# A change to a kernel

A Trainium2 kernel in Tile for eight cores. Each change is traced through the code before it is run; then its result is given, and at the end why.

## The inputs

From the reference program:

~~~python
kernel_name = 'mk_xattn_ffn_d1_seqx_r4_38bf6c'
~~~

The reference program's inputs, by name, type and shape, before any split over the cores:

~~~text
x: bfloat16 [4, 1024, 256]
ctx_1024: bfloat16 [4, 154, 256]
L0_xattn_Wq: bfloat16 [256, 256]
L0_xattn_Wk: bfloat16 [256, 256]
L0_xattn_Wv: bfloat16 [256, 256]
L0_xattn_Wp: bfloat16 [256, 256]
L0_xattn_bp: bfloat16 [256]
L0_xattn_ln_g: bfloat16 [16]
L0_xattn_ln_b: bfloat16 [16]
L0_ffn_W_gate_router: bfloat16 [256, 8]
L0_ffn_expert_bias: bfloat16 [8]
L0_ffn_Wg: bfloat16 [8, 256, 192]
L0_ffn_Wu: bfloat16 [8, 256, 192]
L0_ffn_Wd: bfloat16 [8, 192, 256]
L0_ffn_Wg_s: bfloat16 [256, 192]
L0_ffn_Wu_s: bfloat16 [256, 192]
L0_ffn_Wd_s: bfloat16 [192, 256]
~~~

## The kernel

This version passes the check below.

~~~python
import contextlib
import numpy as np
from concourse import mybir
import concourse.bass as bass
from concourse.libnrt import PhysicalAddress, get_dma_mask_from_physical, logical_to_physical_core_id
F16 = mybir.dt.float16
BF = mybir.dt.bfloat16
F32 = mybir.dt.float32
I32 = mybir.dt.int32
A = mybir.ActivationFunctionType
OP = mybir.AluOpType
AX = mybir.AxisListType
NK = 154
NR = NK - 128
H = 256
GU = 768
WE = GU + 512
def input_shard_spec():
    return {
        "x": (("core_a", "core_b"), "hbm", None),
        "ctx_1024": (("core_a", "core_b"), None, None),
    }
def _constants():
    c = {}
    eye = np.eye(128)
    blk = np.kron(np.eye(8), np.ones((16, 16))) / 16.0
    p = np.arange(128)
    c["ident"] = eye
    c["center"] = eye - blk
    c["quad"] = (p[:, None] // 32 == np.arange(4)[None, :]).astype(np.float64)
    c["par"] = ((p[:, None] // 16) % 2 == np.arange(2)[None, :]).astype(np.float64)
    c["one"] = (p[:, None] % 32 == 16 - 16 * np.arange(2)[None, :]).astype(np.float64)
    c["desc"] = np.tile(8.0 - np.arange(8), (128, 1))
    c["blk"] = blk
    c["ones"] = np.ones((128, 128))
    onesm = np.zeros((128, 2, 32))
    onesr = np.zeros((128, 2, 128))
    for q in range(2):
        onesm[:, q, 16 * q : 16 * q + 16] = 1
        for j in range(4):
            onesr[32 * j : 32 * j + NR, q, 32 * j + 16 * q : 32 * j + 16 * q + 16] = 1
    c["onesm"] = onesm.reshape(128, 64)
    c["onesr"] = onesr.reshape(128, 256)
    off, parts, o = {}, [], 0
    for k, v in c.items():
        off[k] = (o, v.shape[1])
        o += v.shape[1]
        parts.append(v)
    return np.concatenate(parts, 1).astype(np.float16), off
def kernel(tc, ins, outs):
    nc = tc.nc
    ctab, coff = _constants()
    cdram = nc.inline_tensor(ctab, name="ctab")
    x_d = ins["x"][0]
    ctx_d = ins["ctx_1024"][0]
    g = lambda n: ins["L0_" + n]
    PE, ACT, DVE, POOL = nc.tensor, nc.scalar, nc.vector, nc.gpsimd
    E = mybir.EngineType
    with contextlib.ExitStack() as held:
        sb = held.enter_context(tc.sbuf_pool(name="sb", bufs=1))
        ps = held.enter_context(tc.psum_pool(name="ps", bufs=1))
        T = lambda shape, dt, name: sb.tile(shape, dt, name=name)
        R = lambda shape, dt, name, bufs=2: sb.tile(shape, dt, name=name, tag=name, bufs=bufs)
        big = [ps.tile([128, 2, 512], F32, name=f"big{i}") for i in range(2)]
        one = [ps.tile([128, 512], F32, name=f"one{i}") for i in range(4)]
        turns = {"big": 0, "m": 0}
        banks = lambda i: (big[i][:, 0, :], big[i][:, 1, :]) if i < 2 else ((one[2][:], one[3][:]), (one[0][:], one[3][:]))[i - 2]
        def nextbig():
            turns["big"] += 1
            return big[turns["big"] % 2]
        def nextm():
            turns["m"] += 1
            return one[2 + turns["m"] % 2]
        w3 = lambda t, n: t[:].rearrange("p (a b) -> p a b", b=n)
        cst = T([128, ctab.shape[1]], F16, "cst")
        def C(name, lo=0, hi=None):
            o, w = coff[name]
            return cst[:, o + lo : o + (w if hi is None else hi)]
        x = T([128, 4, 256], BF, "x")
        cx = T([77, 2, 256], BF, "cx")
        wq = T([128, 2, 256], BF, "wq")
        wk = T([128, 2, 256], BF, "wk")
        wv = T([128, 2, 256], BF, "wv")
        wp = T([128, 2, 256], BF, "wp")
        gb = T([128, 2], BF, "gb")
        gr = T([1, 32], BF, "gr")
        bp = T([128, 256], BF, "bp")
        wr = T([128, 2, 8], BF, "wr")
        eb = T([128, 8], BF, "eb")
        we = T([128, 9, WE], BF, "we")
        wgu = we[:, :, 0:GU].rearrange("p e (c f) -> p e c f", c=2)
        wd = we[:, :, GU:WE].rearrange("p e (c f) -> p e c f", c=2)
        w2 = lambda n: g(n)[:].rearrange("(c p) d -> p c d", p=128)
        ks = lambda w: w.rearrange("(c p) f -> p c f", p=128)
        s1 = coff["blk"][0]
        xd = x_d.rearrange("(h p t) d -> p h t d", h=2, t=2)
        nc.sync.dma_start(out=cst[:, :s1], in_=cdram[:, :s1])
        nc.scalar.dma_start(out=wq[:], in_=w2("xattn_Wq"))
        nc.gpsimd.dma_start(out=cx[:], in_=ctx_d[:, :].rearrange("(p k) d -> p k d", k=2))
        nc.sync.dma_start(out=x[:, 0:2, :], in_=xd[:, 0])
        nc.scalar.dma_start(out=wk[:], in_=w2("xattn_Wk"))
        nc.sync.dma_start(out=x[:, 2:4, :], in_=xd[:, 1])
        nc.sync.dma_start(out=gr[:, 0:16], in_=g("xattn_ln_g")[:].unsqueeze(0))
        nc.sync.dma_start(out=gr[:, 16:32], in_=g("xattn_ln_b")[:].unsqueeze(0))
        ACT.preload_act_table_set("natural_log_exp_and_others")
        with nc.allow_non_contiguous_dma(reason="16 layer-norm scales, one per partition"):
            nc.gpsimd.dma_start(
                out=gb[:, 0:1], in_=g("xattn_ln_g")[:].unsqueeze(0).unsqueeze(2).broadcast_to([8, 16, 1])
            )
            nc.gpsimd.dma_start(
                out=gb[:, 1:2], in_=g("xattn_ln_b")[:].unsqueeze(0).unsqueeze(2).broadcast_to([8, 16, 1])
            )
        nc.sync.dma_start(out=cst[:, s1:], in_=cdram[:, s1:])
        nc.sync.dma_start(out=wv[:], in_=w2("xattn_Wv"))
        nc.sync.dma_start(out=wp[:], in_=w2("xattn_Wp"))
        nc.sync.dma_start(out=bp[:], in_=g("xattn_bp")[:].partition_broadcast(128))
        nc.sync.dma_start(out=wr[:], in_=ks(g("ffn_W_gate_router")[:]))
        nc.sync.dma_start(out=eb[:], in_=g("ffn_expert_bias")[:].partition_broadcast(128))
        nc.sync.dma_start(out=wgu[:, 8, :, 0:192], in_=ks(g("ffn_Wg_s")[:]))
        nc.sync.dma_start(out=wgu[:, 8, :, 192:256], in_=ks(g("ffn_Wu_s")[:, 128:192]))
        nc.sync.dma_start(out=wgu[:, 8, :, 256:384], in_=ks(g("ffn_Wu_s")[:, 0:128]))
        nc.sync.dma_start(out=wd[:, 8, 0, :], in_=g("ffn_Wd_s")[0:128, :])
        nc.sync.dma_start(out=wd[0:64, 8, 1, :], in_=g("ffn_Wd_s")[128:192, :])
        for e in range(8):
            nc.sync.dma_start(out=wgu[:, e, :, 0:192], in_=ks(g("ffn_Wg")[e]))
            nc.sync.dma_start(out=wgu[:, e, :, 192:256], in_=ks(g("ffn_Wu")[e][:, 128:192]))
            nc.sync.dma_start(out=wgu[:, e, :, 256:384], in_=ks(g("ffn_Wu")[e][:, 0:128]))
        nc.sync.dma_start(out=wd[:, 0:8, 0, :], in_=g("ffn_Wd")[:, 0:128, :].rearrange("e p d -> p e d"))
        nc.sync.dma_start(out=wd[0:64, 0:8, 1, :], in_=g("ffn_Wd")[:, 128:192, :].rearrange("e p d -> p e d"))
        pid = nc.sync.partition_id()
        warm = T([128, 512], F16, "warm")
        DVE.memset(warm[:], 0.0)
        def keep_warm(n, bank=None, experts=None):
            for e in experts or [None] * n:
                rhs = warm[:] if e is None else we[:, 0:8, e : e + 64]
                PE.matmul(bank or big[0][:, 1, :], warm[:, 0:128], rhs, start=True, stop=True)
        keep_warm(5)
        eps = T([128, 1], F32, "eps")
        DVE.memset(eps[:], 1e-5)
        mhalf = T([128, 2], F32, "mhalf")
        DVE.memset(mhalf[:], -0.5)
        ctxT = T([128, 2, 160], BF, "ctxT")
        krem = T([128, 2, 2, 4, 32], F16, "krem")
        vm = T([128, 2, 8, 2, 16], F16, "vm")
        vr = T([128, 2, 2, 4, 2, 16], F16, "vr")
        h1s, h0s, sgs = (
            [[T([128, w], F16, f"{n}_{h}{i}") for i in range(3)] for h in range(2)]
            for n, w in (("h1", H), ("h0", H), ("sg", 512))
        )
        yss = [T([128, 256], F32, f"ys_{i}") for i in range(2)]
        for t in (ctxT, krem, vm, vr, *h1s[0], *h1s[1]):
            DVE.memset(t[:], 0.0)
        ident, center, quad, desc = C("ident"), C("center"), C("quad"), C("desc")
        msk = T([128, 2, 2], F32, "msk_par")
        gq = T([128, 2, 2], F32, "gq")
        bk = T([128, 2], F32, "bk")
        ebf = T([128, 8], F32, "ebf")
        def turn(src, mat, name, copy, dt=F16):
            dst = T([128, 2, 256], dt, name)
            pt = w3(nextm(), 256)
            for cc in range(2):
                for oc in range(2):
                    PE.matmul(
                        pt[:, cc, oc * 128 : oc * 128 + 128], src[:, oc, cc * 128 : cc * 128 + 128], mat,
                        start=True, stop=True,
                    )
            copy(dst[:], pt)
            return dst
        stx = T([128, 4, 6], F32, "stx")
        mvx = T([128, 4, 2], F32, "mvx")
        evx = T([128, 4, 1], BF, "evx")
        xT = T([128, 2, 2, H], F16, "xT")
        px = big[1][:].rearrange("p h (c t) -> p h c t", c=2)
        qh = [T([128, 2, 2, H], F16, f"qh{h}") for h in range(2)]
        qn = [T([128, 2, H], F16, f"qn{h}") for h in range(2)]
        ql = [T([128, 2, H], F32, f"ql{h}") for h in range(2)]
        qr = [T([128, 2, H], F32, f"qr{h}") for h in range(2)]
        qsq = [T([128, 2, H], BF, f"qsq{h}") for h in range(2)]
        xc = T([128, 4, 256], F16, "xc")
        def turn_x(h):
            for t in range(2):
                for cc in range(2):
                    PE.matmul(
                        big[1][:, h, cc * H + t * 128 : cc * H + t * 128 + 128],
                        xc[:, 2 * h + t, cc * 128 : cc * 128 + 128], ident, start=True, stop=True,
                    )
        def xstats(h):
            ts, hs = (2 * h, 2 * h + 1), slice(2 * h, 2 * h + 2)
            for t in ts:
                DVE.bn_stats(stx[:, t, :], x[:, t, :])
            for t in ts:
                DVE.bn_aggr(mvx[:, t, :], stx[:, t, :])
            for t in ts:
                DVE.tensor_scalar(xc[:, t, :], x[:, t, :], mvx[:, t, 0:1], None, OP.subtract)
            POOL.tensor_scalar(evx[:, hs], mvx[:, hs, 1:2], 1e-5, 1e-5, OP.add, OP.mult)
        def q_matmul(h, pq, ocs=range(2)):
            for oc in ocs:
                for cc in range(2):
                    PE.matmul(
                        pq[:, oc, :], wqT[:, cc, oc * 128 : oc * 128 + 128], xT[:, h, cc, :],
                        start=(cc == 0), stop=(cc == 1),
                    )
        def q_eps(h, pqv):
            for t in range(2):
                PE.matmul(
                    pqv[:, :, t * 128 : t * 128 + 128], evx[:, 2 * h + t, :].broadcast_to([128, 128]),
                    ident.unsqueeze(1).broadcast_to([128, 2, 128]), start=(t == 0), stop=False, skip_group_check=True,
                )
        def q_var(h, pqv, c=slice(0, 2)):
            PE.matmul(pqv[:, c], C("blk"), qsq[h][:, c], start=False, stop=True, skip_group_check=True)
        def q_norm(h, c, pq):
            DVE.tensor_tensor(qn[h][:, c], pq[:, c], qr[h][:, c], OP.mult)
        def q_scale(h, c):
            for par in range(2):
                gp, bp_ = gq[:, 0, par : par + 1], gq[:, 1, par : par + 1]
                (DVE, POOL)[par].tensor_scalar(qh[h][:, par, c], qn[h][:, c], gp, bp_, OP.mult, OP.add)
        gsq = T([1, 32], F32, "gsq")
        lim = T([1, 4], F32, "lim")
        unsafe = T([1, 1], I32, "unsafe")
        ksq = T([128, 2, 160], BF, "ksq")
        kl = T([128, 2, 160], F32, "kl")
        kr = T([128, 2, 160], F32, "kr")
        kn = T([128, 2, 160], F16, "kn")
        kp = T([128, 2, 2, 160], F16, "kp")
        half = lambda t: w3(t, H)
        pq0, pqv0, pq1, pqv1 = half(one[0]), half(one[1]), half(one[3]), half(one[1])
        pk = one[2][:, 0:320].rearrange("p (a b) -> p a b", b=160)
        pkv = one[3][:, 0:320].rearrange("p (a b) -> p a b", b=160)
        ptc = one[1][:, 0:308].rearrange("p (c k m) -> p c k m", c=2, k=2)
        wvT = T([128, 2, 256], BF, "wvT")
        wpT = T([128, 2, 256], BF, "wpT")
        ctxR = T([128, 2, 4, 32], BF, "ctxR")
        pv, pvr = one[2][:, 0:256], one[2][:, 256:512]
        def turn_w(src, bank):
            pt = w3(bank, 256)
            for cc in range(2):
                for oc in range(2):
                    PE.matmul(
                        pt[:, cc, oc * 128 : oc * 128 + 128], src[:, oc, cc * 128 : cc * 128 + 128], ident,
                        start=True, stop=True,
                    )
            return pt
        held.enter_context(tc.manual_schedule(engines={E.PE, E.Activation, E.DVE, E.Pool}))
        POOL.tensor_copy(msk[:, 0, :], C("par"))
        POOL.tensor_copy(msk[:, 1, :], C("one"))
        for i in range(2):
            POOL.tensor_tensor(gq[:, i, :], msk[:, 0, :], gb[:, i : i + 1].broadcast_to([128, 2]), OP.mult)
        turns["m"] = 0
        wqT = turn(wq, center, "wqT", ACT.copy)
        keep_warm(1)
        wkT = turn(wk, center, "wkT", ACT.copy)
        xstats(0)
        for cc in range(2):
            for kc in range(2):
                PE.matmul(
                    ptc[:, cc, kc, :], cx[:, kc, cc * 128 : cc * 128 + 128], ident[0:77, 0:77],
                    start=True, stop=True,
                )
        DVE.tensor_copy(ctxT[:, :, 0:NK], ptc.rearrange("p c k m -> p c (k m)"))
        POOL.tensor_copy(ctxR[:], ctxT[:, :, 128:160].unsqueeze(2).broadcast_to([128, 2, 4, 32]))
        turn_x(0)
        ACT.copy(xT[:, 0], px[:, 0])
        for oc in range(2):
            for cc in range(2):
                PE.matmul(
                    pk[:, oc, :], wkT[:, cc, oc * 128 : oc * 128 + 128], ctxT[:, cc, :],
                    start=(cc == 0), stop=(cc == 1),
                )
        ACT.activation(ksq[:], pk, A.Square)
        keep_warm(1)
        xstats(1)
        q_matmul(0, pq0, [0])
        ACT.activation(qsq[0][:, 0], pq0[:, 0], A.Square)
        PE.matmul(pkv, C("blk"), ksq[:], start=True, stop=True)
        ACT.activation(kl[:], pkv, A.Ln, bias=eps[:])
        q_eps(0, pqv0)
        turn_x(1)
        q_var(0, pqv0, 0)
        ACT.activation(ql[0][:, 0], pqv0[:, 0], A.Ln)
        q_matmul(0, pq0, [1])
        ACT.activation(kr[:, 0], kl[:, 0], A.Exp, scale=-0.5)
        ACT.activation(qr[0][:, 0], ql[0][:, 0], A.Exp, scale=-0.5)
        DVE.tensor_tensor(gsq[:], gr[:], gr[:], OP.mult)
        POOL.tensor_tensor(bk[:], gq[:, 1, :], msk[:, 1, :], OP.add)
        DVE.tensor_reduce(lim[:, 0:1], gsq[:, 0:16], AX.X, OP.max)
        DVE.tensor_reduce(lim[:, 1:2], gsq[:, 16:32], AX.X, OP.add)
        DVE.tensor_copy(xT[:, 1], px[:, 1])
        POOL.tensor_scalar(lim[:, 2:3], lim[:, 0:1], 16.0, lim[:, 1:2], OP.mult, OP.add)
        POOL.tensor_scalar(lim[:, 3:4], lim[:, 2:3], 75.0, None, OP.is_le)
        POOL.tensor_scalar(unsafe[:], lim[:, 3:4], -1.0, 1.0, OP.mult, OP.add)
        def k_norm(c):
            DVE.tensor_tensor(kn[:, c], pk[:, c], kr[:, c], OP.mult)
        def k_scale(c):
            for par in range(2):
                (DVE, POOL)[par].tensor_scalar(
                    kp[:, par, c], kn[:, c], gq[:, 0, par : par + 1], bk[:, par : par + 1], OP.mult, OP.add
                )
        k_norm(0)
        q_norm(0, 0, pq0)
        ACT.activation(kr[:, 1], kl[:, 1], A.Exp, scale=-0.5)
        ACT.activation(qsq[0][:, 1], pq0[:, 1], A.Square)
        k_scale(0)
        q_matmul(1, pq1)
        ACT.activation(qsq[1][:], pq1, A.Square)
        pwv = turn_w(wv, big[0][:, 0, :])
        keep_warm(1, big[0][:, 1, :])
        q_var(0, pqv0, 1)
        ACT.activation(ql[0][:, 1], pqv0[:, 1], A.Ln)
        q_scale(0, 0)
        flag = nc.values_load(
            unsafe[0:1, 0:1], engines=[E.PE, E.DVE], min_val=0, max_val=1,
            skip_runtime_bounds_check_because="a comparison's result",
        )
        def keys_rest(c):
            for par in range(2):
                POOL.tensor_tensor(
                    krem[:, par, c, :, 0:NR],
                    kp[:, par, c, 128:NK].unsqueeze(1).broadcast_to([128, 4, NR]),
                    quad.unsqueeze(2).broadcast_to([128, 4, NR]),
                    OP.mult,
                )
        mneg = T([128, 4, 2, 16], F16, "mneg")
        mx = T([128, 4], F32, "mx")
        def shift(h, cs):
            with tc.If(flag > 0):
                for t in range(2):
                    for c in cs:
                        for par in range(2):
                            DVE.memset(mneg[:], 0.0)
                            for jj in range(2):
                                s = big[1][:, 1, :]
                                for u in range(2):
                                    r = slice(64 * jj + 32 * u, 64 * jj + 32 * u + 32)
                                    PE.matmul(
                                        s[:, u * H : u * H + NK], qh[h][r, par, c, t * 128 : t * 128 + 128],
                                        kp[r, par, c, 0:NK], start=True, stop=True,
                                    )
                                DVE.tensor_reduce(
                                    mx[:, 2 * jj : 2 * jj + 2], s.rearrange("p (a b) -> p a b", b=H)[:, :, 0:NK], AX.X, OP.max
                                )
                            DVE.tensor_scalar(mneg[:, :, 1 - par, 0], mx[:], -1.0, None, OP.mult)
                            PE.matmul(big[1][:, 1, 0:128], mneg[:], ident, start=True, stop=True)
                            qs = qh[h][:, par, c, t * 128 : t * 128 + 128]
                            DVE.tensor_tensor(qs, big[1][:, 1, 0:128], qs, OP.add)
        x2 = T([128, 4, 256], F32, "x2")
        hT = T([128, 2, 2, H], F16, "hT")
        po, psm = [one[c][:, 0:H] for c in range(2)], [one[c][:, H : 2 * H] for c in range(2)]
        rs = [T([128, 2, H], F32, f"rs{h}") for h in range(2)]
        oT = [T([128, 2, H], F16, f"oT{h}") for h in range(2)]
        def scores(h, c, jj):
            s = one[2] if jj == 2 else nextbig()
            if jj == 2:
                p = R([128, 1, 2 * H], BF, "pr_", 3)
                for par in range(2):
                    PE.matmul(
                        s[:, par * H : par * H + H], krem[:, par, c], qh[h][:, par, c, :], start=True, stop=True
                    )
                ACT.activation(p[:, 0, :], s[:], A.Exp, scale=0.5)
            else:
                p = R([128, 2, 2 * H], BF, "p", 6)
                for par in range(2):
                    for u in range(2):
                        j = 2 * jj + u
                        r = slice(32 * j, 32 * j + 32)
                        PE.matmul(
                            s[:, u, par * H : par * H + H], kp[r, par, c, 0:128], qh[h][r, par, c, :],
                            start=True, stop=True,
                        )
                ACT.activation(p[:], s[:], A.Exp, scale=0.5)
            return p
        def values(c, pa, pb):
            for dst, w in ((psm, "onesm"), (po, None)):
                for par in range(2):
                    for j in range(4):
                        r = slice(32 * j, 32 * j + 32)
                        lw = vm[:, par, 4 * c + j] if w is None else C("onesm", 32 * par, 32 * par + 32)
                        PE.matmul(
                            dst[c][r, :], lw, (pa, pb)[j // 2][:, j % 2, par * H : par * H + H],
                            start=(dst is psm and par == 0), stop=False, skip_group_check=True,
                            tile_position=(0, 32 * j),
                        )
        def values_rest(c, p):
            for dst, w in ((psm, "onesr"), (po, None)):
                for par in range(2):
                    lw = vr[:, par, c] if w is None else C("onesr", 128 * par, 128 * par + 128)
                    PE.matmul(
                        dst[c], lw, p[:, 0, par * H : par * H + H], start=False, stop=(par == 1),
                        skip_group_check=True,
                    )
        def normalise(h, c):
            if (h, c) == (0, 0):
                DVE.reciprocal(rs[h][:, c, :], psm[c])
            else:
                ls = T([128, H], F32, f"ls{h}{c}")
                ACT.activation(ls[:], psm[c], A.Ln)
                ACT.activation(rs[h][:, c, :], ls[:], A.Exp, scale=-1.0)
        def weigh(h, c):
            DVE.tensor_tensor(oT[h][:, c, :], po[c], rs[h][:, c, :], OP.mult)
        def place_v():
            v4 = pv.rearrange("p (cj q d) -> p cj q d", q=2, d=16)
            vr5 = pvr.rearrange("p (c j q d) -> p c j q d", c=2, j=4, q=2)
            for par in range(2):
                DVE.tensor_copy(vm[:, par, :, par, :], v4[:, :, par, :])
            for c in range(2):
                for par in range(2):
                    DVE.tensor_tensor(
                        vr[:, par, c, :, par, :], vr5[:, c, :, par, :], quad.unsqueeze(2).broadcast_to([128, 4, 16]),
                        OP.mult,
                    )
        wts = T([128, 4, 8], F32, "wts")
        slw = T([128, 4, 8], F32, "slw")
        lst = [T([1, 16], I32, f"lst{h}") for h in range(2)]
        xb = T([128, 4, 256], F16, "xb")
        def bias_x(h):
            hs = slice(2 * h, 2 * h + 2)
            POOL.tensor_tensor(xb[:, hs, :], x[:, hs, :], bp[:].unsqueeze(1).broadcast_to([128, 2, 256]), OP.add)
        def proj_x(h, py):
            PE.matmul(py, ident, xb[:, 2 * h : 2 * h + 2, :], start=True, stop=False, skip_group_check=True)
        def proj(h, py, c):
            for t in range(2):
                PE.matmul(
                    py[:, t, :], oT[h][:, c, t * 128 : t * 128 + 128], wpT[:, c, :], start=False, stop=(c == 1),
                    skip_group_check=True,
                )
        B = lambda name, h, shape=(128, 2, 8), dt=F32: T(list(shape), dt, f"{name}{h}")
        st = [B("st", h, (128, 2, 6)) for h in range(2)]
        mv = [B("mv", h, (128, 2, 2)) for h in range(2)]
        rstd = [B("rstd", h, (128, 2, 1)) for h in range(2)]
        hh = [B("hh", h, (128, 2, 256), F16) for h in range(2)]
        nb = [B("nb", h, (128, 2, 1)) for h in range(2)]
        z, rz, sc, bs, top, mk = ([B(n, h) for h in range(2)] for n in ("z", "rz", "sc", "bs", "top", "mk"))
        act = [B("act", h, dt=F16) for h in range(2)]
        ws = [B("ws", h, (128, 2, 1)) for h in range(2)]
        key, srt = ([B(n, h, (128, 8)) for h in range(2)] for n in ("key", "srt"))
        eq = [B("eq", h, (128, 8, 8)) for h in range(2)]
        pw = [B("pw", h, (128, 2, 8, 8)) for h in range(2)]
        def norm_stats(h, py, t):
            DVE.bn_stats(st[h][:, t, :], py[:, t, :])
        def norm_scale(h):
            for t in range(2):
                DVE.bn_aggr(mv[h][:, t, :], st[h][:, t, :])
            DVE.tensor_scalar_add(rstd[h][:], mv[h][:, :, 1:2], 1e-5)
            POOL.tensor_tensor(rstd[h][:], rstd[h][:], mhalf[:].unsqueeze(2), OP.pow)
        def norm_apply(h, py, t, on_act):
            if not on_act:
                DVE.tensor_scalar(
                    hh[h][:, t, :], py[:, t, :], mv[h][:, t, 0:1], rstd[h][:, t, :], OP.subtract, OP.mult
                )
            else:
                DVE.scalar_tensor_tensor(nb[h][:, t, :], mv[h][:, t, 0:1], -1.0, rstd[h][:, t, :], OP.mult, OP.mult)
                ACT.activation(hh[h][:, t, :], py[:, t, :], A.Identity, bias=nb[h][:, t, :], scale=rstd[h][:, t, :])
        def norm_turn(h, bank):
            ph = bank.bitcast(F16)[:, 0:512].rearrange("p (c t) -> p c t", c=2)
            for t in range(2):
                for cc in range(2):
                    PE.transpose(ph[:, cc, t * 128 : t * 128 + 128], hh[h][:, t, cc * 128 : cc * 128 + 128], ident)
            (DVE.tensor_copy, ACT.copy)[h](hT[:, h], ph)
        def route_scores(h, bank):
            pr = bank[:, 0:16].rearrange("p (t e) -> p t e", t=2)
            for t in range(2):
                for cc in range(2):
                    PE.matmul(
                        pr[:, t, :], hT[:, h, cc, t * 128 : t * 128 + 128], wr[:, cc, :],
                        start=(t == 0 and cc == 0), stop=(cc == 1), skip_group_check=True,
                    )
            if h == 0:
                ACT.activation(sc[h][:], pr, A.Exp, scale=-1.0)
            else:
                DVE.tensor_scalar(z[h][:], pr, 1e-6, -80.0, OP.add, OP.max)
                ACT.activation(sc[h][:], z[h][:], A.Silu)
                DVE.reciprocal(rz[h][:], z[h][:])
        def pick_scores(h):
            if h == 0:
                DVE.tensor_scalar(rz[h][:], sc[h][:], 1e35, 1.0, OP.min, OP.add)
                DVE.reciprocal(sc[h][:], rz[h][:])
            else:
                DVE.tensor_tensor(sc[h][:], sc[h][:], rz[h][:], OP.mult)
        def pick_bias(h):
            DVE.tensor_tensor(bs[h][:], sc[h][:], ebf[:].unsqueeze(1).broadcast_to([128, 2, 8]), OP.add)
        def pick_max(h):
            for t in range(2):
                DVE.max(top[h][:, t, :], bs[h][:, t, :])
        def pick_two(h):
            DVE.tensor_tensor(act[h][:], bs[h][:], top[h][:, :, 1:2].broadcast_to([128, 2, 8]), OP.is_ge)
        def route_pick(h):
            pick_scores(h)
            pick_bias(h)
            pick_max(h)
            pick_two(h)
        def route_count(h, bank):
            pc = bank[:, 256:264]
            for t in range(2):
                PE.matmul(pc, C("ones"), act[h][:, t, :], start=(t == 0), stop=(t == 1))
            POOL.tensor_tensor(mk[h][:], act[h][:], sc[h][:], OP.mult)
            return pc
        def list_key(h, pc):
            DVE.scalar_tensor_tensor(key[h][:], pc, 0.5, desc, OP.is_gt, OP.mult)
        def list_sort(h):
            DVE.max(srt[h][:], key[h][:])
        def list_offsets(h):
            DVE.tensor_scalar(lst[h][:, 0:8], srt[h][0:1, :], -float(WE), 8.0 * WE, OP.mult, OP.add)
        def route_list(h, pc):
            list_key(h, pc)
            list_sort(h)
            list_offsets(h)
        def route_weights(h):
            hs = slice(2 * h, 2 * h + 2)
            DVE.tensor_reduce(ws[h][:], mk[h][:], AX.X, OP.add)
            DVE.tensor_scalar_add(ws[h][:], ws[h][:], 1e-20)
            DVE.reciprocal(ws[h][:], ws[h][:])
            POOL.tensor_tensor(wts[:, hs, :], mk[h][:], ws[h][:].broadcast_to([128, 2, 8]), OP.mult)
            DVE.tensor_tensor(
                eq[h][:], srt[h][:].unsqueeze(2).broadcast_to([128, 8, 8]),
                desc.unsqueeze(1).broadcast_to([128, 8, 8]), OP.is_equal,
            )
            for t in range(2):
                POOL.tensor_tensor(
                    pw[h][:, t], eq[h][:], wts[:, 2 * h + t, :].unsqueeze(1).broadcast_to([128, 8, 8]), OP.mult
                )
        def route_slots(h):
            DVE.tensor_reduce(slw[:, 2 * h : 2 * h + 2, :], pw[h][:], AX.X, OP.add)
        mine = T([128, 4, 256], BF, "mine")
        nh, ny, nd = [0, 0], [0], [1]
        def gate_up(h, off, gu, mid=None):
            x, y = banks(gu)
            for m in range(3):
                for cc in range(2):
                    lo = cc * 384 + m * 128
                    lw = wgu[:, 8, cc, m * 128 : m * 128 + 128] if off is None else flat[:, bass.ds(off, WE)][:, lo : lo + 128]
                    PE.matmul(
                        (x, x, y)[m][:, (m % 2) * H : (m % 2) * H + H], lw, hT[:, h, cc, :],
                        start=(cc == 0), stop=(cc == 1), skip_group_check=True,
                    )
                if m == 1 and mid:
                    mid()
            i = nh[h] % 3
            nh[h] += 1
            ACT.activation(sgs[h][i][:], x, A.Silu)
            return off, x, y, sgs[h][i], h0s[h][i], h1s[h][i]
        def hid0(off, x, y, sg, h0, h1):
            DVE.tensor_tensor(h0[:], y[:, 0:H], sg[:, 0:H], OP.mult)
        def hid1(off, x, y, sg, h0, h1):
            DVE.tensor_tensor(h1[0:64, :], x[64:128, H : 2 * H], sg[0:64, H : 2 * H], OP.mult)
            return off, h0, h1
        def hidden(*g):
            hid0(*g)
            return hid1(*g)
        def shared_down(h, py, off, h0, h1):
            for t in range(2):
                tt = slice(t * 128, t * 128 + 128)
                PE.matmul(py[:, t, :], h0[:, tt], wd[:, 8, 0, :], start=False, stop=False, skip_group_check=True)
                PE.matmul(py[:, t, :], h1[:, tt], wd[:, 8, 1, :], start=False, stop=True, skip_group_check=True)
        def keep_x2(h, py):
            ACT.copy(x2[:, 2 * h : 2 * h + 2, :], py)
        def project(off, h0, h1, bank=None, ts=range(2)):
            if bank is None:
                nd[0] += 1
                bank = one[nd[0] % 2]
            pd = w3(bank, 256)
            ws = [flat[:, bass.ds(off, WE)][:, GU + 256 * c : GU + 256 * c + 256] for c in range(2)]
            for t in ts:
                tt = slice(t * 128, t * 128 + 128)
                PE.matmul(pd[:, t, :], h0[:, tt], ws[0], start=(t == ts[0]), stop=False, skip_group_check=True)
                PE.matmul(pd[:, t, :], h1[:, tt], ws[1], start=False, stop=True, skip_group_check=True)
            return pd
        def add(h, j, t, pd, last=False, dve=False):
            tt = 2 * h + t
            xt = x2[:, tt, :]
            if last or dve or t == 0:
                dst = mine[:, tt, :] if last else xt
                DVE.scalar_tensor_tensor(dst, pd[:, t, :], slw[:, tt, j : j + 1], xt, OP.mult, OP.add)
            else:
                ys = yss[ny[0] % 2]
                ny[0] += 1
                ACT.activation(ys[:], pd[:, t, :], A.Copy, scale=slw[:, tt, j : j + 1])
                POOL.tensor_tensor(xt, ys[:], xt, OP.add)
        flat = we[:].rearrange("p e f -> p (e f)")
        offs = [None, None]
        def offset(h, j):
            if j == 0:
                _, offs[h] = nc.values_load_multi_w_load_instructions(
                    lst[h][0:1, 0:4], engines=[E.PE], min_val=0, max_val=8 * WE,
                    skip_runtime_bounds_check_because="at most eight experts are active, the shared one fills up",
                )
            return offs[h][j]
        def further(h, j):
            return nc.values_load(
                lst[h][0:1, j : j + 1], engines=[E.PE, E.Activation, E.DVE], min_val=0, max_val=8 * WE,
                skip_runtime_bounds_check_because="at most eight experts are active, the shared one fills up",
            )
        def finish(h, prev, banks, late):
            for bank, ts in banks:
                pd = project(*prev[1:], bank=bank, ts=ts)
                for t in ts:
                    if t and late:
                        late()
                    add(h, prev[0], t, pd, last=True)
        def more(h, off, j, prev, gu, bank, last_banks, late=None):
            end = late
            with tc.If(off < 8 * WE) as cmp:
                cur = gate_up(h, off, gu)
                cur = (j, *hidden(*cur))
                if late:
                    late()
                pd = project(*prev[1:], bank=bank)
                add(h, prev[0], 0, pd, dve=True)
                late = lambda: add(h, prev[0], 1, pd, dve=True)
                if j < 7:
                    more(h, further(h, j + 1), j + 1, cur, gu, bank, last_banks, late)
                else:
                    finish(h, cur, last_banks, late)
            with cmp.Else():
                finish(h, prev, last_banks, end)
        py0, py1 = w3(one[3], 256), w3(one[2], 256)
        every = T([128, 2, 8, 512], BF, "every")
        coll = held.enter_context(tc.collective(replica_groups=[list(range(8))], shared_outs=[every[:]], sems=5))
        od = outs[0][:].rearrange("b (r h p t) d -> p h (b r) t d", r=2, h=2, t=2)
        ev = every[:].rearrange("p h r (t d) -> p h r t d", t=2)
        def send(h, pieces):
            for arm in tc.SwitchCoreId([E.Pool]):
                rank = arm.logical % 8
                chip = [logical_to_physical_core_id(arm.logical - rank + r, arm.node_id_4) for r in range(8)]
                masks = [get_dma_mask_from_physical(c, chip[0]) for c in chip]
                to = PhysicalAddress.from_phys(chip[0], node_id=arm.node_id_4)
                if rank == 0 and h == 0:
                    coll.wait_entry_barrier(synchronizes=[every[:]])
                for k, ranks, lo, hi in pieces:
                    if rank == 0:
                        acquire = [ev[:, h, r : r + w, lo:hi] for r, w in ranks]
                        coll.wait_inc(
                            coll.sems[k], sum(m.bit_count() for r, w in ranks for m in masks[r : r + w]), acquire=acquire
                        )
                    elif any(r <= rank < r + w for r, w in ranks):
                        coll.remote_dma(
                            every[:, h, rank, lo * 256 : hi * 256],
                            mine[:, 2 * h + lo : 2 * h + hi, :].rearrange("p t d -> p (t d)"),
                            remote_sem=coll.sems[k], pid=to.pnc, routing_id=to.rid, dma_engine_mask=masks[rank],
                        )
        def store_mine(h):
            nc.sync.dma_start(out=od[:, h, 0], in_=mine[:, 2 * h : 2 * h + 2, :])
        shift(0, [0])
        p00 = scores(0, 0, 0)
        ACT.activation(qr[0][:, 1], ql[0][:, 1], A.Exp, scale=-0.5)
        DVE.tensor_copy(wvT[:], pwv)
        k_norm(1)
        k_scale(1)
        q_eps(1, pqv1)
        q_var(1, pqv1)
        ACT.activation(ql[1][:], pqv1, A.Ln)
        p01 = scores(0, 0, 1)
        q_norm(0, 1, pq0)
        q_scale(0, 1)
        keys_rest(0)
        for cc in range(2):
            PE.matmul(pv, ctxT[:, cc, 0:128], wvT[:, cc, :], start=(cc == 0), stop=(cc == 1))
        for cc in range(2):
            PE.matmul(pvr, ctxR[:, cc], wvT[:, cc, :], start=(cc == 0), stop=(cc == 1), skip_group_check=True)
        keep_warm(2, big[1][:, 1, :])
        shift(0, [1])
        place_v()
        keep_warm(1, big[1][:, 1, :])
        ACT.activation(qr[1][:], ql[1][:], A.Exp, scale=-0.5)
        p10 = scores(0, 1, 0)
        values(0, p00, p01)
        keys_rest(1)
        for c in range(2):
            q_norm(1, c, pq1)
        for c in range(2):
            q_scale(1, c)
        pr0 = scores(0, 0, 2)
        p11 = scores(0, 1, 1)
        pwp = turn_w(wp, one[1][:])
        pr1 = scores(0, 1, 2)
        values_rest(0, pr0)
        shift(1, [0, 1])
        q00 = scores(1, 0, 0)
        q01 = scores(1, 0, 1)
        DVE.tensor_copy(wpT[:], pwp)
        normalise(0, 0)
        POOL.tensor_copy(ebf[:], eb[:])
        bias_x(0)
        bias_x(1)
        POOL.memset(wd[64:128, :, 1, :], 0.0)
        weigh(0, 0)
        values(1, p10, p11)
        values_rest(1, pr1)
        normalise(0, 1)
        qr0 = scores(1, 0, 2)
        q10 = scores(1, 1, 0)
        proj_x(0, py0)
        proj(0, py0, 0)
        q11 = scores(1, 1, 1)
        weigh(0, 1)
        qr1 = scores(1, 1, 2)
        proj(0, py0, 1)
        values(0, q00, q01)
        norm_stats(0, py0, 0)
        norm_stats(0, py0, 1)
        norm_scale(0)
        values_rest(0, qr0)
        normalise(1, 0)
        values(1, q10, q11)
        values_rest(1, qr1)
        normalise(1, 1)
        norm_apply(0, py0, 0, False)
        norm_apply(0, py0, 1, False)
        proj_x(1, py1)
        keep_warm(1)
        weigh(1, 0)
        norm_turn(0, big[1][:, 0, :])
        proj(1, py1, 0)
        weigh(1, 1)
        route_scores(0, big[1][:, 1, :])
        proj(1, py1, 1)
        sha = gate_up(0, None, 0)
        route_pick(0)
        norm_stats(1, py1, 0)
        keep_warm(1, one[1][:], [0])
        pc = route_count(0, one[0])
        keep_warm(1, one[1][:], [192, 256, GU, GU + 256])
        route_list(0, pc)
        norm_stats(1, py1, 1)
        norm_scale(1)
        a0 = gate_up(0, offset(0, 0), 1)
        sha = hidden(*sha)
        norm_apply(1, py1, 0, False)
        norm_apply(1, py1, 1, True)
        shared_down(0, py0, *sha)
        a1 = gate_up(0, offset(0, 1), 0)
        a0 = (0, *hidden(*a0))
        norm_turn(1, one[0][:])
        keep_x2(0, py0)
        route_weights(0)
        a2 = gate_up(0, offset(0, 2), 1)
        a1 = (1, *hidden(*a1))
        route_scores(1, one[1])
        route_slots(0)
        pd0 = project(*a0[1:])
        add(0, 0, 1, pd0)
        a3 = gate_up(0, offset(0, 3), 0)
        hid0(*a2)
        pick_scores(1)
        a2 = (2, *hid1(*a2))
        pick_bias(1)
        pick_max(1)
        pick_two(1)
        pd1 = project(*a1[1:])
        add(0, 1, 1, pd1)
        counts = []
        shb = gate_up(1, None, 1, mid=lambda: counts.append(route_count(1, one[3])))
        add(0, 0, 0, pd0)
        n0 = further(0, 4)
        list_key(1, *counts)
        hid0(*a3)
        list_sort(1)
        a3 = (3, *hid1(*a3))
        list_offsets(1)
        pd2 = project(*a2[1:])
        add(0, 1, 0, pd1)
        add(0, 2, 1, pd2)
        shb = hidden(*shb)
        add(0, 2, 0, pd2)
        more(0, n0, 4, a3, 3, one[1], [(one[3], range(2))])
        b0 = gate_up(1, offset(1, 0), 0)
        n1 = further(1, 4)
        held.enter_context(tc.manual_schedule(engines={E.SP}))
        send(0, [(0, [(1, 7)], 0, 2)])
        with tc.If(pid == 0):
            store_mine(0)
            for rr in (slice(1, 4), slice(4, 8)):
                nc.sync.dma_start(out=od[:, 0, rr].rearrange("p r t d -> p r (t d)"), in_=every[:, 0, rr])
        route_weights(1)
        shared_down(1, py1, *shb)
        keep_x2(1, py1)
        b1 = gate_up(1, offset(1, 1), 1)
        b0 = (0, *hidden(*b0))
        b2 = gate_up(1, offset(1, 2), 2)
        b1 = (1, *hidden(*b1))
        route_slots(1)
        pd0 = project(*b0[1:])
        add(1, 0, 1, pd0)
        b3 = gate_up(1, offset(1, 3), 0)
        b2 = (2, *hidden(*b2))
        add(1, 0, 0, pd0)
        pd1 = project(*b1[1:])
        add(1, 1, 0, pd1)
        add(1, 1, 1, pd1)
        pd2 = project(*b2[1:])
        b3 = (3, *hidden(*b3))
        add(1, 2, 0, pd2)
        more(
            1, n1, 4, b3, 1, one[0], [(one[3], range(1)), (one[2], range(1, 2))],
            late=lambda: add(1, 2, 1, pd2, dve=True),
        )
        send(1, [(1 + 2 * t + n, [(1, 3), (4, 4)][n : n + 1], t, t + 1) for t in range(2) for n in range(2)])
        with tc.If(pid == 0):
            store_mine(1)
            for t in range(2):
                for rr in (slice(1, 4), slice(4, 8)):
                    nc.sync.dma_start(out=od[:, 1, rr, t], in_=ev[:, 1, rr, t])
~~~

## The check

Each version is built for the chip and then run in the instruction-level simulator with its race detector on. The run must end, and the outputs must be finite and agree with the reference within bounds. A version can fail by a data race, a semaphore race, a deadlock, NaN or inf, wrong values, a read of memory that it has not written, or a refusal by the build. The simulator fills memory that was never written with NaN and refuses most reads of bytes that still belong to an earlier tile. Tile gives a tile its slot at its first write; tiles of one tag take their slots in the order in which the code first writes them, while other ready work may be reordered; a deadlock over slots is found when the kernel is built. The race detector takes semaphore waits and drains, with what follows from them, as order. Queue order serves between TensorE's matmuls and transposes, except in the row-tile case below; on another engine it does not order a compute instruction's write after an earlier compute instruction's read, whatever the distance. It also counts as data races, when nothing orders them, two engines on one PSUM bank and 32-partition quadrant, reads included; two matmuls from different row tiles of one tiling mode into one bank and quadrant; and two Pool instructions in which different Q7 cores both read or both write the same 16 partitions, the cores being counted from each operand's start partition. A wait on an engine's compute instruction covers its earlier compute instructions. Most reads of SBUF or PSUM bytes last written under another tensor's name are refused, padding included.

## Change 1, to the kernel above

~~~diff
--- before.py
+++ after.py
@@ -286,7 +286,7 @@
         DVE.tensor_reduce(lim[:, 1:2], gsq[:, 16:32], AX.X, OP.add)
         DVE.tensor_copy(xT[:, 1], px[:, 1])
         POOL.tensor_scalar(lim[:, 2:3], lim[:, 0:1], 16.0, lim[:, 1:2], OP.mult, OP.add)
-        POOL.tensor_scalar(lim[:, 3:4], lim[:, 2:3], 75.0, None, OP.is_le)
+        POOL.tensor_scalar(lim[:, 3:4], lim[:, 2:3], 0.0, None, OP.is_le)
         POOL.tensor_scalar(unsafe[:], lim[:, 3:4], -1.0, 1.0, OP.mult, OP.add)
         def k_norm(c):
             DVE.tensor_tensor(kn[:, c], pk[:, c], kr[:, c], OP.mult)
@@ -299,18 +299,18 @@
         q_norm(0, 0, pq0)
         ACT.activation(kr[:, 1], kl[:, 1], A.Exp, scale=-0.5)
         ACT.activation(qsq[0][:, 1], pq0[:, 1], A.Square)
+        q_matmul(1, pq1)
+        flag = nc.values_load(
+            unsafe[0:1, 0:1], engines=[E.PE, E.DVE], min_val=0, max_val=1,
+            skip_runtime_bounds_check_because="a comparison's result",
+        )
         k_scale(0)
-        q_matmul(1, pq1)
         ACT.activation(qsq[1][:], pq1, A.Square)
         pwv = turn_w(wv, big[0][:, 0, :])
         keep_warm(1, big[0][:, 1, :])
         q_var(0, pqv0, 1)
         ACT.activation(ql[0][:, 1], pqv0[:, 1], A.Ln)
         q_scale(0, 0)
-        flag = nc.values_load(
-            unsafe[0:1, 0:1], engines=[E.PE, E.DVE], min_val=0, max_val=1,
-            skip_runtime_bounds_check_because="a comparison's result",
-        )
         def keys_rest(c):
             for par in range(2):
                 POOL.tensor_tensor(
@@ -670,10 +670,10 @@
         pr0 = scores(0, 0, 2)
         p11 = scores(0, 1, 1)
         pwp = turn_w(wp, one[1][:])
+        shift(1, [0, 1])
         pr1 = scores(0, 1, 2)
+        q00 = scores(1, 0, 0)
         values_rest(0, pr0)
-        shift(1, [0, 1])
-        q00 = scores(1, 0, 0)
         q01 = scores(1, 0, 1)
         DVE.tensor_copy(wpT[:], pwp)
         normalise(0, 0)
@@ -691,8 +691,8 @@
         proj(0, py0, 0)
         q11 = scores(1, 1, 1)
         weigh(0, 1)
+        proj(0, py0, 1)
         qr1 = scores(1, 1, 2)
-        proj(0, py0, 1)
         values(0, q00, q01)
         norm_stats(0, py0, 0)
         norm_stats(0, py0, 1)
~~~

### Trace

1. Hunks in order.
 - `75.0` becomes `0.0` in the comparison that feeds `unsafe`, the flag of every `shift`.
 - `q_matmul(1, pq1)` (one[3]) goes ahead of `k_scale(0)`. `flag = nc.values_load(...)` moves up, between those two.
 - `shift(1, [0, 1])` goes ahead of `pr1`. `q00` (big[1], tag p) goes ahead of `values_rest(0, pr0)`.
 - `proj(0, py0, 1)` (one[3]) goes ahead of `qr1` (one[2], tag pr_).

2. Threshold. `lim[:, 2:3]` is 16·max(g²) + Σb², and it is finite and not negative. For any nonzero scale it exceeds 0: with g = 1 and b = 0 it is 16. Under the old line 16 ≤ 75 gives 1, so `unsafe` = -1+1 = 0. Under the new line 16 ≤ 0 gives 0, so `unsafe` = 1. Hence `with tc.If(flag > 0)` is now entered in all three calls: shift(0,[0]), shift(0,[1]) and shift(1,[0,1]). The drawn scales are not printed; only all-zero scales would leave the branch closed.

3. Flag load. Is `unsafe` written before the load? `POOL.tensor_scalar(unsafe[:], ...)` stands above `k_norm(0)`, and its inputs come from DVE reductions earlier still. PE and DVE wait on Pool, which waits on nothing later. There is no cycle and no unwritten byte.

4. `q_matmul(1, pq1)` writes one[3], where `pkv` was. The `kl` activation, earlier in code, has read that. Its input `xT[:, 1]` is written by the DVE copy above. Moving it past `k_scale(0)`, which is on DVE and Pool, crosses no dependency.

5. Body of the branch, first trip: h=0, t=0, c=0, par=0, jj=0. `s = big[1][:, 1, :]` is one 2 KiB bank. Its previous content, `px[:, 1]`, was read by `DVE.tensor_copy(xT[:, 1], px[:, 1])`, so the entry is ordered.
 - u=0: r = 0:32; the matmul writes columns 0:154 on 128 partitions.
 - u=1: r = 32:64; the matmul writes columns 256:410 of the same bank on 128 partitions.
 Both have K=32 and M=128, so the tiling mode is the same, with row tiles 0 and 32.

6. Does something order u=0 before u=1? The two lines are adjacent on PE, and the `tensor_reduce` that would force a wait comes after both. Their columns are disjoint, so there is no data dependency either. The Trainium skill's PSUM page says different row tiles may not access one bank at the same time and that software must synchronise them; the tensor engine page describes matmuls in distinct row groups as running concurrently. The check counts exactly this pair as a data race, queue order notwithstanding. Does `scores` share the pattern? There `s[:, u, ...]` puts u=0 and u=1 in separate banks, so the ordinary path avoids it; `shift` does not.

7. Middle trip, jj=1: r = 64:96 and 96:128, the same bank. It follows the reduction of jj=0, so the two jj rounds are ordered by DVE, yet the inner pair conflicts again. Last trip (h=1, t=1, c=1, par=1, jj=1): the same pair again. The K=128 `mneg` matmul then follows the reductions through `mx`, so it adds no such pair.

8. Moved `shift(1, [0, 1])`. It reads `qh[1]`, written by `q_scale(1, c)` above it, and both halves of `kp`, written by then. Its bank was last used by p10's scores, read by the ACT exponential. p11 sits in big[0]. It finishes before `q00` reads `qh[1]`. Nothing new there beyond the pair of step 5.

9. Pools. Tag p has 6 slots: p00, p01, p10, p11, q00, q01. q10 takes p00's slot after `values(0, p00, p01)`. Tag pr_ has 3: pr0, pr1, qr0; qr1 takes pr0's after `values_rest(0, pr0)`, still earlier in PE order. No slot cycle appears.

10. `proj(0, py0, 1)` needs `oT[0][:, 1]` from `weigh(0, 1)`, directly above. one[3] is apart from qr1's one[2], and the later `norm_stats` still follow. This closes.

11. Weighing: the reorderings keep their producers. The changed threshold opens a branch whose first two matmuls come from row tiles 0 and 32 into one bank and all its quadrants with no wait. That stands on every schedule once the flag is 1, and is met at `shift(0, [0])`, before any value question could arise. The forecast is a data race on PSUM; the remaining doubt is over whether the branch already ran with the drawn scales in the passing version.

Verdict before the run: it fails with a data race (chance of passing: 20 in 100).

### Result

The version failed with a data race.

~~~text
concourse.bass_interp.WorkerRaceCondition: Worker process crashed during simulation: 1 (exit code 1), 2 (exit code 1), 3 (exit code 1), 4 (exit code 1), 5 (exit code 1), 6 (exit code 1), 7 (exit code 1), 8 (exit code 1)
Worker 1 raised bass_rust.PsumBankConflict: PSUM bank conflict (core 0): PE WRITE(big1_101) and the earlier PE WRITE(big1_101) both use PSUM bank 3, partitions 0-31, and nothing orders them: the earlier instruction is PE instruction #100 and engine PE is only synchronized with PE instructions through #78. PSUM collision: two Tensor Engine matmuls from different row tiles (stationary operands at SBUF partitions 0 and 32, tiling mode 32x128) write the same PSUM bank quadrant (partitions 0-127 and 0-127) without ordering. The PE array runs different row tiles of one tiling mode concurrently; on t [cut]
Prior Instruction I-397 :  PE Matmult out=[dt.float32@big1_101_set+512:[[1024, 128], [1, 154]]] in=[dt.float16@kp_240_set:[[640, 32], [1, 154]], dt.float16@qh0_222_set:[[1024, 32], [1, 128]]] start_tensor_calc=True stop_tensor_calc=True tile_size=(32, 128) tile_position=(0, 0) ldweights=False  layer=timed_kernel
Current Instruction I-398 :  PE Matmult out=[dt.float32@big1_101_set+768:[[1024, 128], [1, 154]]] in=[dt.float16@kp_240_set+20480:[[640, 32], [1, 154]], dt.float16@qh0_222_set+32768:[[1024, 32], [1, 128]]] start_tensor_calc=True stop_tensor_calc=True tile_size=(32, 128) tile_position=(32, 0) ldweights=False  update:S[PE_88]+=2 layer=timed_kernel
Prior Instruction Traceback:
File "kernel.py", line 641, in kernel
shift(0, [0])
File "kernel.py", line 334, in shift
PE.matmul(
~~~

## Trying a fix

Steps 5 and 6 found this fault. I-397 (+512) and I-398 (+768) are `shift(0, [0])`'s u=0 and u=1 matmuls into PSUM bank 3, from row tiles 0 and 32. A repair must order each such pair; reducing after every matmul does so within the one bank.

~~~diff
--- before.py
+++ after.py
@@ -328,15 +328,12 @@
                         for par in range(2):
                             DVE.memset(mneg[:], 0.0)
-                            for jj in range(2):
-                                s = big[1][:, 1, :]
-                                for u in range(2):
-                                    r = slice(64 * jj + 32 * u, 64 * jj + 32 * u + 32)
-                                    PE.matmul(
-                                        s[:, u * H : u * H + NK], qh[h][r, par, c, t * 128 : t * 128 + 128],
-                                        kp[r, par, c, 0:NK], start=True, stop=True,
-                                    )
-                                DVE.tensor_reduce(
-                                    mx[:, 2 * jj : 2 * jj + 2], s.rearrange("p (a b) -> p a b", b=H)[:, :, 0:NK], AX.X, OP.max
+                            for j in range(4):
+                                s = big[1][:, 1, 0:NK]
+                                r = slice(32 * j, 32 * j + 32)
+                                PE.matmul(
+                                    s, qh[h][r, par, c, t * 128 : t * 128 + 128],
+                                    kp[r, par, c, 0:NK], start=True, stop=True,
                                 )
+                                DVE.tensor_reduce(mx[:, j : j + 1], s, AX.X, OP.max)
                             DVE.tensor_scalar(mneg[:, :, 1 - par, 0], mx[:], -1.0, None, OP.mult)
                             PE.matmul(big[1][:, 1, 0:128], mneg[:], ident, start=True, stop=True)
~~~

Each matmul now overwrites the columns that the previous reduction reads, so Tile makes PE wait for DVE, and DVE has waited for the previous row tile. All four maxima still reach `mx` before `mneg`. The bank count is unchanged. The remaining risk is that the rest of the branch, now run in all three calls, hides a second fault in its in-place query update or in the values; the algebra cancels in the softmax, so a pass is likely. Chance of passing: 82 in 100.

The patched version passed the check.

The pass confirms that one reduction after each matmul gives the order that was missing, with the branch open and the moves kept; the patched version was not run on a chip. The patch cures the fault and gives up the overlap of a pair's two matmuls. "A repair must order each such pair" is too strict: giving each u its own bank of `big[1]`, as `scores` does, would also remove the conflict; that was not run. "Each matmul" is too wide: the first of a call follows no reduction of that call. No hunk was tested alone.

## Why change 1 failed

The rule that decides is on the Trainium skill's PSUM page: different row tiles may not access one bank at the same time, and software must synchronise them. Before the change 75.0 kept the branch closed on the drawn inputs, which protected the same lines. A chip would be harmed: the page measured error 1004 for such writes at four or more fp32 columns; here there are 154 each.

The trace in hindsight. Step 6 decided it, and step 2 supplied the entry into the branch. The results settle the doubt of step 11: the branch runs in the failing version, at the first call. The passing kernel holds the same pair and was not refused, so the branch stayed closed there. The trace named no second fault. Its closing of the moved `shift(1, [0, 1])`, the pools and `proj(0, py0, 1)` agrees with the patched version, which keeps those moves and passes.

To carry over. When a change to a constant can open a runtime branch that the test inputs may have left closed, check the branch's body as new code; here, look for matmuls of one tiling mode whose SBUF operands lie in different row tiles and that write one PSUM bank and quadrant with no wait between them.
